# A change to a kernel

A Trainium2 kernel in raw Bass for eight cores. Each change is traced through the code before it is run; then its result is given, and at the end why.

## The inputs

From the reference program:

~~~python
kernel_name = 'mk_seq_postln_d2_jaxref_r8_e6acd0'
~~~

The reference program's inputs, by name, type and shape, before any split over the cores:

~~~text
L0_attn_x: float32 [16, 256, 256]
L0_attn_Wqkv: float32 [768, 256]
L0_attn_Wproj: float32 [256, 256]
L0_ffn_gate_w: float32 [704, 256]
L0_ffn_up_w: float32 [704, 256]
L0_ffn_down_w: float32 [256, 704]
L0_ffn_gate_s: float32 [704]
L0_ffn_up_s: float32 [704]
L0_ffn_down_s: float32 [256]
L1_attn_W_qkv: float32 [8192, 256]
L1_attn_W_z: float32 [4096, 256]
L1_attn_W_a: float32 [32, 256]
L1_attn_W_b: float32 [32, 256]
L1_attn_conv_w: float32 [8192, 1, 4]
L1_attn_A_log: float32 [32]
L1_attn_dt_bias: float32 [32]
L1_attn_norm_w: float32 [128]
L1_attn_W_out: float32 [256, 4096]
L1_ffn_gate_W_packed: int32 [2048, 128]
L1_ffn_gate_scales: float32 [2048, 8]
L1_ffn_up_W_packed: int32 [2048, 128]
L1_ffn_up_scales: float32 [2048, 8]
L1_ffn_down_W_packed: int32 [256, 1024]
L1_ffn_down_scales: float32 [256, 64]
~~~

## The kernel

This version passes the check below. Parts that the changes do not touch are left out, as marked.

~~~python
from contextlib import ExitStack
import concourse.bass as bass
from concourse import mybir
P = 128
F32 = mybir.dt.float32
F32R = mybir.dt.float32r
F16 = mybir.dt.float16
F8 = mybir.dt.float8e4
I32 = mybir.dt.int32
U8 = mybir.dt.uint8
SIGNS = 0x80808080 - (1 << 32)
ALU = mybir.AluOpType
ACT = mybir.ActivationFunctionType
AX = mybir.AxisListType
# ... lines 15 to 70 stand in the diff
    with ExitStack() as ctx:
        def sb(name, shape, dt=F32):
            return ctx.enter_context(nc.sbuf_tensor("sa_" + name, shape, dt))
        bank = ctx.enter_context(nc.psum_tensor("sa_banks", [P, 8, 512], F32))
        w = sb("w_qkv", [P, 2, 768])
        wp = sb("w_proj", [P, 2, 256])
        qz = sb("q_parity", [P, NB, 2, 2, 256])
        kz = sb("k_parity", [P, NB, 2, 2, 256])
        row_of = sb("own_rows", [P, 2])
        minus_of = sb("minus_rows", [P, 2])
        V = sb("v_rows", [P, NB, 2, H, 32])
        S = sb("scores", [P, 4, 384])
        MX = sb("neg_max", [P, NB, 2, 2, 2, P])
        ET = sb("exps", [P, ETS, 2, 512])
        OT = sb("out_sums", [P, 2, 256])
# ... lines 86 to 92 stand in the diff
        s = {k: nc.alloc_semaphore("sa_s_" + k) for k in names}
        ctx.callback(nc.all_engine_barrier)
        ctx.callback(nc.clear_and_free_semaphores, list(s.values()))
        block = ctx.enter_context(nc.Block())
        SUMS, ROWS = 6, 7
        def heads(n):
            b, u = divmod(n, H // 2)
            return b, u // 4, u // 2 % 2, (2 * (u % 2), 2 * (u % 2) + 1)
        def steps(score, turn, weigh, out_turn, out_project, turn_rows, low_rows):
# ... lines 102 to 108 left out
            for j in range(UNITS - LEAD, UNITS + 4):
# ... lines 110 to 114 left out
                elif j == 16:
                    turn_rows(0)
# ... lines 117 to 119 left out
            out_project(1)
            turn_rows(1)
            low_rows(1)
        order = []
        steps(*(lambda i, what=what: order.append((what, i)) for what in "score turn weigh out_turn out_project turn_rows low_rows".split()))
        order = [(what, i) for what, i in order if what != "low_rows" and (what != "weigh" or i < UNITS)]
# ... lines 126 to 131 stand in the diff
                return s["k_kept"], 1
            done = {"score": s["maxed"], "turn": s["biased"], "weigh": s["exps"], "out_turn": s["aoT"], "out_project": s["res"], "turn_rows": norm.s_low}
            return done[order[k][0]], order[k][1] + 1
        @block.sync
        def _(sp):
            sp.dma_start(w[:, :, 0:512], w_qkv[:, :, 0:512]).then_inc(s["qk_loaded"], 16)
            sp.dma_start(XT[:, :, 0:256], xT[:, :, 0:256]).then_inc(s["qk_loaded"], 16)
            for dst, src in constants:
                sp.dma_start(dst, src).then_inc(s["constants"], 16)
            sp.dma_start(w[:, :, 512:768], w_qkv[:, :, 512:768]).then_inc(s["rest_loaded"], 16)
            sp.dma_start(XT[:, :, 256:512], xT[:, :, 256:512]).then_inc(s["rest_loaded"], 16)
            for k in range(unpack.n):
                unpack.sync_load(sp, k)
            sp.dma_start(wp[:, :, :], w_proj).then_inc(s["w_proj"], 16)
            for dst, src in later:
                sp.dma_start(dst, src).then_inc(s_later, 16)
            sp.wait_ge(s_later, 16 * len(later))
        @block.gpsimd
        def _(pool):
            g = nc.gpsimd
            def weigh(j):
                if j < UNITS:
                    pool.wait_ge(s["exps"], j + 1)
                    blocks = ET[:, j % ETS, :, :].rearrange("p i (c r t) -> p (i c) r t", c=2, r=2)[:, :, 0, :]
                    g.affine_select(blocks, blocks, [[0, 4], [1, P]], ALU.is_ge, 0.0, base=0, channel_multiplier=-1).then_inc(s["masked"], 1)
                if j in (1, 3, 5):
# ... lines 158 to 163 stand in the diff
            g.memset(V[:, :, :, :, :], 0.0).then_inc(s["cleared"], 1)
            pool.wait_ge(s["cleared"], 1)
            g.memset(V[:, :, :, :, 16:17], 1.0).then_inc(s["cleared"], 1)
            steps(nothing, nothing, weigh, nothing, out_project, nothing, nothing)
        @block.tensor
        def _(pe):
            t = nc.tensor
            def project(b, k, name, at):
                for ct in range(2):
                    for kk in range(2):
# ... lines 174 to 182 left out
            def score(n):
                b, ct, e, pair = heads(n)
                at = banks("score", n)
                pe.wait_ge(*before("score", n))
# ... lines 187 to 189 left out
                for lo, hi in ((0, P), (P, 256)):
                    for i, j in enumerate(pair):
                        rows = slice(32 * j, 32 * j + 32)
# ... lines 193 to 207 left out
            def turn(k):
# ... lines 209 to 211 left out
                pe.wait_ge(*before("turn", k))
# ... lines 213 to 216 left out
                last.then_inc(s["turned"], 1)
            def cross(n):
                b, ct, e, pair = heads(n)
                at = banks("weigh", n)
                pe.wait_ge(s["biased"], n // 4 + 1)
                pe.wait_ge(*before("weigh", n))
                for k, lo, width in ((0, 0, 256), (1, 256, P)):
                    for i, j in enumerate(pair):
                        rows = slice(32 * j, 32 * j + 32)
# ... lines 226 to 239 left out
            def turn_sums(g):
# ... lines 241 to 247 left out
                last.then_inc(s["rows_turned"], 1)
# ... lines 249 to 255 left out
            def out_turn(b):
                at = banks("out_turn", b)[0]
                pe.wait_ge(s["ao"], 4 * b + 4)
                pe.wait_ge(*before("out_turn", b))
                for ct in range(2):
                    for qt in range(2):
                        o = ct * 256 + qt * P
                        last = t.transpose(bank[:, at, o:o + P], ao[:, qt, ct * P:ct * P + P], c["ident"][:, :])
                last.then_inc(s["ao_turned"], 1)
            def out_project(b):
                at = banks("out_project", b)[0]
                pe.wait_ge(s["aoT"], b + 1)
                pe.wait_ge(*before("out_project", b))
                pe.wait_ge(s["w_proj"], 16)
                for qt in range(2):
                    for ct in range(2):
                        last = t.matmul(bank[:, at, qt * 256:qt * 256 + 256], aoT[:, ct, qt * P:qt * P + P], wp[:, ct, :], start=ct == 0, stop=ct == 1)
# ... lines 273 to 279 stand in the diff
            project(0, 0, "q_done", SUMS)
            project(0, 1, "k_done", ROWS)
            pe.wait_ge(s["constants"], 16 * len(constants))
            steps(score, turn, weigh, out_turn, out_project, turn_rows, low_rows)
        @block.scalar
        def _(act):
            a = nc.scalar
            a.preload_act_table(ACT.Exp)
            def keep_q(b):
                act.wait_ge(s["q_done"], b + 1)
                for e in range(2):
                    a.activation(qz[:, b, :, e, :], bank[:, SUMS, :].rearrange("p (k t) -> p k t", k=2), ACT.Copy, scale=c["parity"][:, e:e + 1]).then_inc(s["q_kept"], 1)
# ... lines 292 to 296 left out
            def keep_v(b, at):
# ... lines 298 to 300 left out
                a.activation(V[:, b, :, :, 0:16], bank[:, at, :].rearrange("p (k h d) -> p k h d", k=2, d=16), ACT.Copy).then_inc(s["v_kept"], 1)
# ... lines 302 to 311 left out
            def weigh(j):
# ... lines 313 to 318 left out
                if j % 2 and 3 <= j <= UNITS + 1:
                    g = (j - 3) // 2
                    act.wait_ge(s["summed"], g + 1)
                    if g >= 2:
                        act.wait_ge(s["rows_turned"], g - 1)
                    a.activation(OT[:, g % 2, :], bank[:, SUMS, 0:256], ACT.Copy).then_inc(s["sums_kept"], 1)
            def out_turn(b):
                act.wait_ge(s["ao_turned"], b + 1)
                if b:
# ... lines 328 to 334 stand in the diff
            keep_q(0)
            steps(score, nothing, weigh, out_turn, nothing, turn_rows, nothing)
        @block.vector
        def _(dve):
            v = nc.vector
            def score(n):
                b, ct, e, pair = heads(n)
                at = banks("score", n)
# ... lines 343 to 351 left out
            def turn(k):
                b, ct = divmod(k, 2)
                dve.wait_ge(s["turned"], k + 1)
                rows = qz[:, b, ct, :, :]
                v.tensor_tensor(rows, bank[:, banks("turn", k)[0], :].rearrange("p (e t) -> p e t", e=2), rows, ALU.add).then_inc(s["biased"], 1)
            def weigh(j):
                if j % 2 and 5 <= j <= UNITS + 3:
                    g = (j - 5) // 2
                    b, ct, e, _ = heads(2 * g)
                    rows = bank[:, ROWS, 0:256].rearrange("p (t j c) -> p t j c", t=2, j=4)
                    dve.wait_ge(s["rows_turned"], g + 1)
                    v.reciprocal(rsum[:, g % 2, :, :], rows[:, :, :, 16]).then_inc(s["rsum"], 1)
# ... lines 364 to 366 left out
                    v.tensor_tensor(ao[:, :, :].rearrange("p t (c j e d) -> p c e t j d", c=2, j=4, e=2)[:, ct, e, :, :, :], rows[:, :, :, 0:16],
                                    rsum[:, g % 2, :, :].unsqueeze(3).to_broadcast([P, 2, 4, 16]), ALU.mult).then_inc(s["ao"], 1)
# ... lines 369 to 371 left out
            def out_project(b):
                if b == 0:
                    dve.wait_ge(s_later, 16 * len(later))
                dve.wait_ge(s["projected"], b + 1)
                rows = X[:, b * 2:b * 2 + 2, :]
                v.tensor_tensor(rows, bank[:, banks("out_project", b)[0], :].rearrange("p (t e) -> p t e", t=2), rows, ALU.add).then_inc(s["res"], 1)
                dve.wait_ge(s["res"], b + 1)
                norm.vector_stats(nc, dve, X, b)
                norm.vector_var(nc, dve, b)
# ... lines 381 to 387 stand in the diff
            v.memset(c["eps6"][:, :], 1e-6)
            v.memset(c["mhalf"][:, :], -0.5)
            dve.wait_ge(s["constants"], 16 * len(constants))
            v.tensor_scalar(row_of[:, :], c["parity"][:, :], -4.0, None, ALU.mult)
            v.tensor_scalar(minus_of[:, :], c["parity"][:, :], 4.0, None, ALU.mult).then_inc(s["parities"], 1)
            v.tensor_copy(c["ident16"][:, :], c["ident"][:, :])
            dve.wait_ge(s["k_done"], 1)
            dve.wait_ge(s["parities"], 1)
            for e in range(2):
                v.tensor_scalar(kz[:, 0, :, e, :], bank[:, ROWS, :].rearrange("p (k t) -> p k t", k=2), row_of[:, e:e + 1], minus_of[:, 1 - e:2 - e],
# ... lines 398 to 404 stand in the diff
    first_col = [sum(sizes[:i]) for i in range(IT)]
    with ExitStack() as ctx:
        def sb(what, shape, dt=F32):
            return ctx.enter_context(nc.sbuf_tensor(f"{name}_{what}", shape, dt))
        bank = ctx.enter_context(nc.psum_tensor(name + "_banks", [P, 8, 512], F32))
        gact = sb("gate_act", [P, 2, 512])
        h = sb("inter", [P, 2, 512])
# ... lines 412 to 426 stand in the diff
        def stored(i):
            o, m = first_col[i], sizes[i]
            if scaled_by is None:
                return wgu[:, :, :, o:o + m].rearrange("p a k n -> p (a k) n"), wd[0:m, i, :]
            return wgu[:, :, :, o:o + m], wd[:, i % 2, i // 2 * 256:i // 2 * 256 + 256]
        def whole(i):
            return stored(i) if scaled_by is None else (guw[:, i % 2, :, :], dnw[:, i % 2, :])
        def rest_of_weights(engine, nc_engine, i):
            m = sizes[i]
            engine.wait_ge(s["w_high"], i + 1)
            if i >= RING:
                engine.wait_ge(s["down"], i - RING + 1)
            gu, dn = whole(i)
            nc_engine.tensor_tensor(wL[:, i % RING, :, 0:m], gu, wH[:, i % RING, :, 0:m], ALU.subtract)
            nc_engine.tensor_tensor(dL[0:m, i % RING, :], dn, dH[0:m, i % RING, :], ALU.subtract).then_inc(s["w_low"], 1)
        @block.gpsimd
        def _(pool):
            g = nc.gpsimd
            for i in range(IT):
# ... lines 446 to 449 left out
                else:
                    if i == 0:
                        pool.wait_ge(s_scales, 16 * 24)
                    if i >= 2:
                        pool.wait_ge(s["w_low"], i - 1)
                    gu, dn = stored(i)
                    o = first_col[i]
                    by = scales[:, 0:2, o:o + P].unsqueeze(2).to_broadcast([P, 2, 2, P])
                    g.tensor_tensor(guw[:, i % 2, :, :].rearrange("p (a k) n -> p a k n", a=2), gu, by, ALU.mult)
                    g.tensor_tensor(dnw[:, i % 2, :], dn, scales[:, 2, i // 2 * 256:i // 2 * 256 + 256], ALU.mult).then_inc(s["w_scaled"], 1)
                    if i == 0:
                        before.gpsimd_rstd(nc, pool, c["mhalf"], 0)
            if ahead is not None:
# ... lines 463 to 469 stand in the diff
                for k in range(2):
                    sp.wait_ge(norm.s_xn, 2 * k + 2)
                    sp.dma_start(out[:, 2 * k:2 * k + 2, :], X[:, 2 * k:2 * k + 2, :]).then_inc(s_stored, 16)
                sp.wait_ge(s_stored, 32)
        @block.tensor
        def _(pe):
            t = nc.tensor
            def down(i):
                m = sizes[i]
                pe.wait_ge(s["h_low"], i + 1)
                for tt in range(4):
                    for k, (a, b) in enumerate(((hH, dH), (hH, dL), (hL, dH))):
                        last = t.matmul(bank[:, 4 + tt, 0:256], a[0:m, i % HRING, tt * P:tt * P + P], b[0:m, i % RING, :],
                                        start=i == 0 and k == 0, stop=i == IT - 1 and k == 2)
                    if i == IT - 1 and tt % 2:
                        last.then_inc(s["down_half"], 1)
                if i < IT - 1:
# ... lines 487 to 493 stand in the diff
                    if i >= 2:
                        pe.wait_ge(s[free], i - 1)
                        if m < P:
                            pe.sem_inc(s["passed"], 1)
                    n = 0
                    for w, x in ((wH, XH), (wH, XL), (wL, XH)) if before is None else ((wH, XH), (wL, XH), (wH, XL)):
                        if w is wL:
                            pe.wait_ge(s["w_low"], i + 1)
                        elif x is XL and before is not None:
                            pe.wait_ge(before.s_low, 1)
                        for kk in range(2):
                            last = t.matmul(bank[0:m, b + i % 2, :], w[:, i % RING, 2 * a + kk, 0:m], x[:, kk, :], start=n == 0, stop=n == 5)
                            n += 1
                    last.then_inc(s[what], 1)
                if i >= LAG:
                    down(i - LAG)
# ... lines 510 to 516 stand in the diff
            def split(i):
                m = sizes[i]
                gu, dn = whole(i)
                if scaled_by is not None:
                    act.wait_ge(s["w_scaled"], i + 1)
                if i >= RING:
                    act.wait_ge(s["down"], i - RING + 1)
                a.activation(wH[:, i % RING, :, 0:m], gu, ACT.Copy)
                a.activation(dH[0:m, i % RING, :], dn, ACT.Copy).then_inc(s["w_high"], 1)
            def high(i):
                m = sizes[i]
                act.wait_ge(s["inter"], i + 1)
                if i >= HRING:
                    act.wait_ge(s["down"], i - HRING + 1)
                a.activation(hH[0:m, i % HRING, :], h[0:m, i % 2, :], ACT.Copy).then_inc(s["h_high"], 1)
# ... lines 532 to 538 stand in the diff
                    act.wait_ge(s["inter"], i - 1)
                scale = whole_scale if gate_scale is None else gate_scale[0:m, i:i + 1]
                a.activation(gact[0:m, i % 2, :], bank[0:m, i % 2, :], func, scale=scale).then_inc(s["gate_kept"], 1)
                if i + 2 < IT:
                    split(i + 2)
                high(i)
                if ahead is not None and i == IT - 2:
                    a.activation(ahead[1], ahead[0], ACT.Copy).then_inc(s["ahead_high"], 1)
# ... lines 547 to 553 stand in the diff
            def low(i):
                m = sizes[i]
                dve.wait_ge(s["h_high"], i + 1)
                if i >= HRING:
                    dve.wait_ge(s["down"], i - HRING + 1)
                v.tensor_tensor(hL[0:m, i % HRING, :], h[0:m, i % 2, :], hH[0:m, i % HRING, :], ALU.subtract).then_inc(s["h_low"], 1)
            if scaled_by is not None:
                before.vector_stats(nc, dve, X, 0)
                before.vector_var(nc, dve, 0)
# ... lines 563 to 566 left out
            for i, m in enumerate(sizes):
                dve.wait_ge(s["gate_kept"], i + 1)
                dve.wait_ge(s["upped"], i + 1)
                if i >= 2:
                    dve.wait_ge(s["h_low"], i - 1)
                dve.sem_inc(s["passed"], 1)
                if up_scale is None:
                    ins = v.scalar_tensor_tensor(h[0:m, i % 2, :], bank[0:m, 2 + i % 2, :], whole_scale, gact[0:m, i % 2, :], ALU.mult, ALU.mult)
                else:
                    ins = v.scalar_tensor_tensor(h[0:m, i % 2, :], bank[0:m, 2 + i % 2, :], up_scale[0:m, i:i + 1], gact[0:m, i % 2, :], ALU.mult, ALU.mult)
                ins.then_inc(s["inter"], 1)
                if scaled_by is not None and i + 2 < IT:
                    rest_of_weights(dve, v, i + 2)
# ... lines 580 to 600 stand in the diff
    def __init__(self, ctx, nc, packed, values):
        self.nc, self.packed, self.n = nc, packed, len(packed)
        self.words = ctx.enter_context(nc.sbuf_tensor("up_words", [P, self.n, 2048], I32))
        self.bytes = ctx.enter_context(nc.sbuf_tensor("up_bytes", [P, self.n, 512], I32))
        self.part = ctx.enter_context(nc.sbuf_tensor("up_parts", [P, 2, 512], I32))
        self.values = values
        names = ["loaded%d" % k for k in range(self.n)] + "joined parts made".split()
        self.s = {k: ctx.enter_context(nc.semaphore("s_up_" + k)) for k in names}
    def sync_load(self, sp, k):
        sp.dma_start(self.words[:, k, :], self.packed[k]).then_inc(self.s[f"loaded{k}"], 16)
# ... lines 611 to 637 left out
class Decays:
    def __init__(self, ctx, nc, c, XT, w_ab, ab_rows, bank, spare, nbeta, NT, scratch):
        self.nc, self.c, self.XT, self.bank, self.nbeta, self.NT = nc, c, XT, bank, nbeta, NT
        self.tmp = spare[:, 0, 0:4 * NT * 32].rearrange("p (k t h) -> p k t h", k=4, t=NT)
        self.cols = spare[:, 1, 0:NT * 32]
        self.turned = ctx.enter_context(nc.sbuf_tensor("decay_rows", [P, P], F32))
        self.w, self.row = w_ab, ab_rows
        self.scratch, self.s_scratch = scratch
        self.s = {k: ctx.enter_context(nc.semaphore("s_ab_" + k)) for k in ("projected", "scalar", "vector", "cast", "turned", "kept")}
        self.ab = bank[:, 0, 0:NT * 64].rearrange("p (t n) -> p t n", n=64)
        self.first = bank[:, 1:3, :].rearrange("p b (j t) -> p (b j) t", j=2)
    def sync_store(self, sp):
        sp.wait_ge(self.s["kept"], 1)
        for tt in range(self.NT):
            sp.dma_start(self.scratch[tt // 2, :, tt % 2, :], self.turned[tt * 32:tt * 32 + 32, :]).then_inc(self.s_scratch, 16)
# ... lines 653 to 668 left out
    def tensor_turn(self, pe):
        self.nc.tensor.transpose(self.bank[:, 3, 0:P], self.cols, self.c["ident"][:, :]).then_inc(self.s["turned"], 1)
    def scalar_row(self, act):
        self.nc.scalar.activation(self.row[:, 2, :], self.row[:, 1, :], ACT.Exp).then_inc(self.s["scalar"], 1)
# ... lines 673 to 683 left out
    def scalar_decays(self, act):
        act.wait_ge(self.s["vector"], 3)
        self.nc.scalar.activation(self.cols.rearrange("p (t h) -> p t h", t=self.NT), self.tmp[:, 1, :, :], ACT.Exp, scale=-1.0).then_inc(self.s["scalar"], 1)
    def scalar_rows(self, act):
        act.wait_ge(self.s["turned"], 1)
        self.nc.scalar.activation(self.turned[:, :], self.bank[:, 3, 0:P], ACT.Copy).then_inc(self.s["kept"], 1)
    def vector_inputs(self, dve):
        dve.wait_ge(self.s["projected"], 1)
        self.nc.vector.tensor_tensor(self.tmp[:, 0, :, :], self.ab[:, :, 0:32], self.row[:, 0, :].unsqueeze(1).to_broadcast([P, self.NT, 32]),
                                     ALU.add).then_inc(self.s["vector"], 1)
    def vector_logs(self, dve):
        v, s, tmp = self.nc.vector, self.s, self.tmp
        dve.wait_ge(s["scalar"], 5)
        v.scalar_tensor_tensor(tmp[:, 0, :, :], tmp[:, 0, :, :], 0.0, tmp[:, 2, :, :], ALU.max, ALU.add).then_inc(s["vector"], 1)
        dve.wait_ge(s["vector"], 2)
        v.tensor_tensor(tmp[:, 1, :, :], tmp[:, 0, :, :], self.row[:, 2, :].unsqueeze(1).to_broadcast([P, self.NT, 32]), ALU.mult).then_inc(s["vector"], 1)
    def vector_beta(self, dve):
        v, s, tmp = self.nc.vector, self.s, self.tmp
        dve.wait_ge(s["scalar"], 4)
        v.tensor_scalar(tmp[:, 3, :, :], tmp[:, 3, :, :], -1.0, -1.0, ALU.mult, ALU.add).then_inc(s["vector"], 1)
        dve.wait_ge(s["vector"], 4)
        v.reciprocal(self.nbeta[:, :, :], tmp[:, 3, :, :]).then_inc(s["vector"], 1)
def linear_attention(nc, c, X, XT, XH, XL, scratch, w_in, w_out, taps, first_loads, MP2, moves, NH, NP):
    N = NH
    NT = 4 * NP
    with ExitStack() as ctx:
        def sb(name, shape, dt=F32):
            return ctx.enter_context(nc.sbuf_tensor(name, shape, dt))
        def sem(name):
            return ctx.enter_context(nc.semaphore(name))
        bank = ctx.enter_context(nc.psum_tensor("delta_banks", [P, 8, 512], F32))
# ... lines 715 to 723 left out
        norm = sb("qk_norm", [P, 8])
# ... lines 725 to 734 left out
        pair = sb("pair_columns", [P, P], F16)
# ... lines 736 to 781 left out
        def packed(x, lv):
# ... lines 783 to 789 left out
        def _(sp):
            for i in range(NH + 3):
# ... lines 792 to 805 left out
                if 0 < i < NH:
                    if i >= 2:
                        sp.wait_ge(s["scanned"], i * 4)
                    sp.dma_start(aspread[:, :, :].rearrange("p (b j) n -> p b (j n)", b=2),
                                 scratch[0][:, 2 * i:2 * i + 2, :, :].rearrange("b j t n -> b (j t n)").unsqueeze(0).to_broadcast([P, 2, 512])).then_inc(s["spread"], 16)
# ... lines 811 to 816 left out
            for dst, src, loaded in moves:
                sp.dma_start(dst, src).then_inc(loaded, 16)
        @block.gpsimd
        def _(pool):
            g = nc.gpsimd
            def seeds(m):
# ... lines 823 to 826 left out
                g.tensor_copy(nbs[:, :, :].rearrange("p t (b j) -> p t b j", b=2),
                              nbeta[:, :, m * 2:m * 2 + 2].rearrange("p (b t) j -> p t b j", t=2)).then_inc(s["cols"], 1)
                pool.wait_ge(s["cols"], m + 1)
# ... lines 830 to 833 left out
            def kqv_low(m):
                pool.wait_ge(s["kqv_high"], m)
                g.tensor_tensor(wL[:, :, :], w[:, :, :], wH[:, :, :], ALU.subtract).then_inc(s["kqv_low"], 1)
            def z_low(m):
                pool.wait_ge(s["z_high"], m + 1)
                g.tensor_tensor(wzL[:, :, :], wz[:, :, :], wzH[:, :, :], ALU.subtract).then_inc(s["z_low"], 1)
            def square(m, which):
# ... lines 841 to 845 left out
                else:
                    pool.wait_ge(decays.s["turned"], 1)
                g.tensor_tensor(sq[:, which, :], cv[:, K + which, :], cv[:, K + which, :], ALU.mult).then_inc(s["sq_done"], 1)
            def rnorm(m, which):
# ... lines 850 to 853 left out
                g.tensor_tensor(rr[:, o:o + 4], norm[:, o:o + 4], c["mhalf"][:, 0:4], ALU.pow).then_inc(s["rnorm"], 1)
            def wo_low(o):
                pool.wait_ge(s["out_high"], o + 1)
                g.tensor_tensor(woL[:, :, :], wo[:, :, :], woH[:, :, :], ALU.subtract).then_inc(s["out_low"], 1)
            def y_low(o):
                pool.wait_ge(s["y_high"], o + 1)
                g.tensor_tensor(yL[:, :, :], yT[:, :, :], yH[:, :, :], ALU.subtract).then_inc(s["y_low"], 1)
            def gain_pow(o):
                pool.wait_ge(s["gain_in"], o + 1)
                g.tensor_tensor(ogp[:, :], og[:, :], c["mhalf"][:, 0:8], ALU.pow).then_inc(s["gain_pow"], 1)
            def scale_rows(o):
                pool.wait_ge(s["gain_done"], o + 1)
                pool.wait_ge(s["y_raw"], o * 2 + 2)
                for t in range(1 if o == N - 1 else 2):
                    rows_t = y[:, t, :].rearrange("p (k d) -> p k d", k=4)
                    g.tensor_tensor(rows_t, rows_t, gain[:, 4 * t:4 * t + 4].unsqueeze(2).to_broadcast([P, 4, P]), ALU.mult).then_inc(s["y_scaled"], 1)
# ... lines 870 to 881 left out
            def front():
                g.memset(pair[:, :], 1.0).then_inc(s["pair"], 1)
                pool.wait_ge(s["pair"], 1)
# ... lines 885 to 895 left out
            def step(n):
                later, ahead, now, solving, output = heads_at(n)
# ... lines 898 to 910 left out
            def drain():
                before, last = N - 2, N - 1
# ... lines 913 to 920 left out
        def _(act):
            a = nc.scalar
            def scale_out(m, ct):
# ... lines 924 to 928 left out
                a.activation(cv[:, ct, :], bank[:, PB[ct], :], ACT.Copy, scale=cw[:, m % 2, ct, 3:4]).then_inc(s["conv_scaled"], 1)
            def kqv_high(m):
                act.wait_ge(s["kqv_loaded"], m * 16)
                act.wait_ge(s["proj"], m * 4)
                a.activation(wH[:, :, :], w[:, :, :], ACT.Copy).then_inc(s["kqv_high"], 1)
            def z_high(m):
# ... lines 935 to 937 left out
                a.activation(wzH[:, :, :], wz[:, :, :], ACT.Copy).then_inc(s["z_high"], 1)
            def wo_high(o):
# ... lines 940 to 942 left out
                a.activation(woH[:, :, :], wo[:, :, :], ACT.Copy).then_inc(s["out_high"], 1)
            def y_high(o):
# ... lines 945 to 947 left out
                a.activation(yH[:, :, :], yT[:, :, :], ACT.Copy).then_inc(s["y_high"], 1)
            def silu(m, ct):
                act.wait_ge(s["conv_done"], m * 4 + ct + 1)
                a.activation(cv[:, ct, :], cv[:, ct, :], ACT.Silu).then_inc(s["silu_done"], 1)
            def norm_of(m, which):
                act.wait_ge(s["ss_done"], m * 2 + which + 1)
                a.activation(norm[:, 4 * which:4 * which + 4], bank[:, PB[which], 0:4], ACT.Identity, bias=c["eps6"][:, 0:1]).then_inc(s["norm_done"], 1)
            def keep_v(m, half):
                act.wait_ge(s["v_turned"], m * 2 + half + 1)
                if m >= 2:
                    act.wait_ge(s["r2_kept" if half else "r1_kept"], m - 1)
# ... lines 959 to 1019 left out
            def step(n):
                later, ahead, now, solving, output = heads_at(n)
# ... lines 1022 to 1058 left out
            def drain():
                before, last = N - 2, N - 1
# ... lines 1061 to 1073 left out
        def _(dve):
# ... lines 1075 to 1084 left out
            def scan(m, k):
# ... lines 1086 to 1091 left out
                by = aspread if m else decays.first
# ... lines 1093 to 1133 left out
            def gated(h, j):
# ... lines 1135 to 1150 left out
            def first_t(n):
# ... lines 1152 to 1154 left out
                v.tensor_tensor(T16[:, :, :].rearrange("p g (k t) -> p (g k) t", k=4), M16[:, :, :].rearrange("p g (k t) -> p (g k) t", k=4),
                                pair[:, :].unsqueeze(1).to_broadcast([P, 8, P]), ALU.mult).then_inc(s["t_first"], 1)
            def residual(h, half):
                dve.wait_ge(s["r2" if half else "r1"], h + 1)
                if half:
                    dve.wait_ge(s["v2_kept"], h + 1)
                v.tensor_tensor(RR[:, :], bank[:, WB, :], VT2[:, h % 2, half, :], ALU.add).then_inc(s["r2_kept" if half else "r1_kept"], 1)
            def solved(h, half):
                dve.wait_ge(s["c2" if half else "c1"], h + 1)
                v.tensor_tensor(W[:, half, :], bank[:, WB, :], W0[:, :], ALU.add).then_inc(s["w2_kept" if half else "w1_kept"], 1)
            def carried(h):
                dve.wait_ge(s["v2"], h + 1)
                rows = VT2[:, h % 2, 1, :]
                v.tensor_tensor(rows, bank[:, WB, :], rows, ALU.add).then_inc(s["v2_kept"], 1)
# ... lines 1169 to 1190 left out
            def step(n):
                later, ahead, now, solving, output = heads_at(n)
# ... lines 1193 to 1231 left out
            def drain():
                before, last = N - 2, N - 1
# ... lines 1234 to 1255 left out
        def _(pe):
# ... lines 1257 to 1280 left out
            def turn_v(m, half):
                pe.wait_ge(s["silu_done"], m * 4 + V1 + 1)
                if m >= 3:
                    pe.wait_ge(s["added"], (m - 3) * 2 + half + 1)
# ... lines 1285 to 1288 left out
            def keys(m, b):
# ... lines 1290 to 1298 left out
                for r, rhs in ((0, kn[:, :]), (1, cv[:, Q, :])):
                    to = keys_bank(m, b, r)
# ... lines 1301 to 1394 left out
            def residual(h, half):
                pe.wait_ge(s["w0b_kept" if half else "w0a_kept"], h + 1)
                pe.wait_ge(s["minus_i"], h + 1)
                products(h, matrix(h, 0, 2 * half), W0, "r2" if half else "r1")
            def correction(h, half):
                pe.wait_ge(s["r2_kept" if half else "r1_kept"], h + 1)
# ... lines 1401 to 1404 left out
            def rows_out(h, half):
                to = rows_bank(h, half)
                if half == 0:
                    pe.wait_ge(s["w2_kept" if to == WB else "w1_kept"], h + 1)
# ... lines 1409 to 1418 left out
            def step(n):
                later, ahead, now, solving, output = heads_at(n)
# ... lines 1421 to 1462 left out
            def drain():
                before, last = N - 2, N - 1
# ... lines 1465 to 1484 left out
def program(nc, a, out, NB=16, NH=16):
    NT = 2 * NB
    with ExitStack() as ctx:
        def sb(name, shape, dt=F32):
            return ctx.enter_context(nc.sbuf_tensor(name, shape, dt))
        X = sb("X", [P, NT, 256])
        XT = sb("XT", [P, 2, NT * P])
        XH, XL = sb("XT_high", [P, 2, NT * P], F32R), sb("XT_low", [P, 2, NT * P], F32R)
# ... lines 1493 to 1496 left out
        s_out = ctx.enter_context(nc.semaphore("s_out"))
        scratch = (nc.dram_tensor("decay_scratch", (NT // 2, 32, 2, P), F32, kind="Internal").ap(), ctx.enter_context(nc.semaphore("s_scratch")))
        s_later = ctx.enter_context(nc.semaphore("s_later"))
# ... lines 1500 to 1502 left out
        w_high, w_low = sb("w_kqv_high", [P, 2, 512], F32R), sb("w_kqv_low", [P, 2, 512], F32R)
        w_ab, ab_rows = sb("w_ab_sb", [P, 2, 64]), sb("ab_rows", [P, 3, 32])
        values = sb("f1_values", [P, 3, 2, 2048], F8)
        with ExitStack() as own:
            def sw(name, shape):
                return own.enter_context(nc.sbuf_tensor(name, shape, F32))
            wgu, wd = sw("f0_wgu", [P, 2, 2, 704]), sw("f0_wd", [P, 6, 256])
            gs, us, ds = sw("f0_gs", [P, 6]), sw("f0_us", [P, 6]), sw("f0_ds", [P, 256])
            later = [(X[:, :, :], a["x"])]
            later += [const(k) for k in ("level", "norm_w")]
            later += [(w_kqv[:, :, :], a["w_in"][0][:, :, 0:512]), (taps[:, 0, :, :], a["taps"][0]), (w_ab[:, :, :], a["w_ab"]),
                      (ab_rows[:, 0:2, :], a["rows"].to_broadcast([P, 2, 32]))]
            later += [(wgu[:, 0, :, :], a["wg0"]), (wgu[:, 1, :, :], a["wu0"]),
# ... lines 1516 to 1523 stand in the diff
            assert (NH - 1) % 3 == 0
            scales = matrices[:, 1:3, :, :, :].rearrange("p a k b t -> p (a k b t)").rearrange("p (m n) -> p m n", m=3)
            s_scales = own.enter_context(nc.semaphore("f1_scales_loaded"))
# ... lines 1527 to 1533 stand in the diff
    def feat(w):
        return w.reshape(-1, 2, 128).transpose(2, 1, 0)
    x = i["L0_attn_x"]
    B = x.shape[0]
    T = B * 256
    xf = x.reshape(T, 256)
    a = {"x": xf.reshape(T // 128, 128, 256).transpose(1, 0, 2), "xT": feat(xf)}
# ... lines 1541 to 1544 left out
    def cols(s):
# ... lines 1546 to 1569 left out
    after = np.where(r[None] > r[:, None], np.float32(1e30), np.float32(0))
# ... lines 1571 to 1587 left out
~~~

## The check

Each version is built for the chip and then run in the instruction-level simulator with its race detector on. The run must end, and the outputs must be finite and agree with the reference within bounds. A version can fail by a data race, a semaphore race, a deadlock, NaN or inf, wrong values, a read of memory that it has not written, or a refusal by the build. The simulator fills memory that was never written with NaN and refuses most reads of bytes that still belong to an earlier tile. The race detector takes semaphore waits and drains, with what follows from them, as order. Queue order serves between TensorE's matmuls and transposes, except in the row-tile case below; on another engine it does not order a compute instruction's write after an earlier compute instruction's read, whatever the distance. It also counts as data races, when nothing orders them, two engines on one PSUM bank and 32-partition quadrant, reads included; two matmuls from different row tiles of one tiling mode into one bank and quadrant; and two Pool instructions in which different Q7 cores both read or both write the same 16 partitions, the cores being counted from each operand's start partition. A wait on an engine's compute instruction covers its earlier compute instructions. Most reads of SBUF or PSUM bytes last written under another tensor's name are refused, padding included.

## Change 1, to the kernel above

~~~diff
--- before.py
+++ after.py
@@ -15,56 +15,61 @@
 LN_EPS = 1e-5
 CORES = 8
 class Norm:
-    def __init__(self, ctx, nc, name, tiles):
+    def __init__(self, ctx, nc, name, tiles, groups=1, strided=False):
         def sb(what, shape):
             return ctx.enter_context(nc.sbuf_tensor(f"{name}_{what}", shape, F32))
-        self.tiles = tiles
-        self.stats = sb("stats", [P, tiles, 6])
-        self.mv = sb("mean_var", [P, tiles, 2])
-        self.var = sb("var_eps", [P, tiles])
-        self.rstd = sb("rstd", [P, tiles])
+        self.tiles, self.groups, self.strided = tiles, groups, strided
+        self.stats = sb("stats", [P, groups, tiles, 6])
+        self.mv = sb("mean_var", [P, groups, tiles, 2])
+        self.var = sb("var_eps", [P, groups, tiles])
+        self.rstd = sb("rstd", [P, groups, tiles])
         names = "var_steps rstd_done xn_done xn_turned high_kept low_kept".split()
         self.s_step, self.s_rstd, self.s_xn, self.s_turned, self.s_high, self.s_low = (ctx.enter_context(nc.semaphore(f"{name}_{n}")) for n in names)
+    def tile(self, u, k):
+        return k * self.groups + u if self.strided else u * self.tiles + k
+    def part(self, columns, u):
+        if self.strided:
+            return columns.rearrange("p a (k g c) -> p (a k) g c", g=self.groups, c=P)[:, :, u, :]
+        n = self.tiles * P
+        return columns[:, :, u * n:u * n + n]
     def vector_stats(self, nc, dve, X, u):
         for k in range(self.tiles):
-            last = nc.vector.bn_stats(self.stats[:, k, :], X[:, u * self.tiles + k, :])
+            last = nc.vector.bn_stats(self.stats[:, u, k, :], X[:, self.tile(u, k), :])
         last.then_inc(self.s_step, 1)
     def vector_var(self, nc, dve, u):
         dve.wait_ge(self.s_step, u * 3 + 1)
         for k in range(self.tiles):
-            last = nc.vector.bn_aggr(self.mv[:, k, :], self.stats[:, k, :])
+            last = nc.vector.bn_aggr(self.mv[:, u, k, :], self.stats[:, u, k, :])
         last.then_inc(self.s_step, 1)
         dve.wait_ge(self.s_step, u * 3 + 2)
-        nc.vector.tensor_scalar(self.var[:, :], self.mv[:, :, 1], LN_EPS, None, ALU.add).then_inc(self.s_step, 1)
+        nc.vector.tensor_scalar(self.var[:, u, :], self.mv[:, u, :, 1], LN_EPS, None, ALU.add).then_inc(self.s_step, 1)
     def gpsimd_rstd(self, nc, pool, mhalf, u):
         pool.wait_ge(self.s_step, u * 3 + 3)
-        nc.gpsimd.tensor_tensor(self.rstd[:, :], self.var[:, :], mhalf[:, 0:self.tiles], ALU.pow).then_inc(self.s_rstd, 1)
+        nc.gpsimd.tensor_tensor(self.rstd[:, u, :], self.var[:, u, :], mhalf[:, 0:self.tiles], ALU.pow).then_inc(self.s_rstd, 1)
     def vector_rows(self, nc, dve, X, u):
         dve.wait_ge(self.s_rstd, u + 1)
         for k in range(self.tiles):
-            row = X[:, u * self.tiles + k, :]
-            nc.vector.tensor_scalar(row, row, self.mv[:, k, 0:1], self.rstd[:, k:k + 1], ALU.subtract, ALU.mult).then_inc(self.s_xn, 1)
-    def tensor(self, nc, pe, X, banks, ident, u, odd_even):
+            row = X[:, self.tile(u, k), :]
+            nc.vector.tensor_scalar(row, row, self.mv[:, u, k, 0:1], self.rstd[:, u, k:k + 1], ALU.subtract, ALU.mult).then_inc(self.s_xn, 1)
+    def tensor(self, nc, pe, X, pair, ident, u, odd_even):
+        to = pair.rearrange("p a (k c) -> p a k c", c=P)
         for k in range(self.tiles):
             pe.wait_ge(self.s_xn, u * self.tiles + k + 1)
             for kk in range(2):
                 cols = slice(kk, 256, 2) if odd_even else slice(kk * P, kk * P + P)
-                last = nc.tensor.transpose(banks[kk][:, k * P:k * P + P], X[:, u * self.tiles + k, cols], ident[:, :])
+                last = nc.tensor.transpose(to[:, kk, k, :], X[:, self.tile(u, k), cols], ident[:, :])
         last.then_inc(self.s_turned, 1)
-    def scalar(self, nc, act, banks, XT, XH, u):
+    def scalar(self, nc, act, pair, XH, u, XT=None):
         act.wait_ge(self.s_turned, u + 1)
-        n = self.tiles * P
-        for kk in range(2):
-            for out in ((XH,) if XT is None else (XT, XH)):
-                last = nc.scalar.activation(out[:, kk, u * n:u * n + n], banks[kk][:, 0:n], ACT.Copy)
-            last.then_inc(self.s_high, 1)
-    def vector_low(self, nc, dve, banks, XH, XL, u):
-        n = self.tiles * P
-        for kk in range(2):
-            dve.wait_ge(self.s_high, u * 2 + kk + 1)
-            last = nc.vector.tensor_tensor(XL[:, kk, u * n:u * n + n], banks[kk][:, 0:n], XH[:, kk, u * n:u * n + n], ALU.subtract)
-        last.then_inc(self.s_low, 1)
-def softmax_attention(nc, c, X, XT, XH, XL, xT, w_qkv, w_proj, NB, constants, later, s_later, packed, values):
+        if XT is not None:
+            nc.scalar.activation(self.part(XT, u), self.turned(pair), ACT.Copy)
+        nc.scalar.activation(self.part(XH, u), self.turned(pair), ACT.Copy).then_inc(self.s_high, 1)
+    def vector_low(self, nc, dve, pair, XH, XL, u):
+        dve.wait_ge(self.s_high, u + 1)
+        nc.vector.tensor_tensor(self.part(XL, u), self.turned(pair), self.part(XH, u), ALU.subtract).then_inc(self.s_low, 1)
+    def turned(self, pair):
+        return pair.rearrange("p a (k c) -> p (a k) c", c=P) if self.strided else pair
+def softmax_attention(nc, c, X, XT, XH, XL, xT, w_qkv, w_proj, NB, constants, later, s_later, packed, values, to_scale):
     H = 16
     UNITS = NB * H // 2
     LEAD, SETS, ETS = 6, 3, 6
@@ -86,7 +91,7 @@
         rsum = sb("rsums", [P, 2, 2, 4])
         ao = sb("out_rows", [P, 2, 256])
         aoT = sb("out_cols", [P, 2, 256])
-        norm = Norm(ctx, nc, "sa_norm", 2)
+        norm = Norm(ctx, nc, "sa_norm", 2, groups=2)
         unpack = Unpack(ctx, nc, packed, values)
         names = ("qk_loaded rest_loaded constants w_proj cleared parities q_done k_done v_done q_kept k_kept v_kept scored maxed turned biased crossed exps masked "
                  "summed sums_kept rows_turned rsum ao ao_turned aoT projected res").split()
@@ -126,6 +131,9 @@
         def banks(what, i):
             k = 2 * (order.index((what, i)) % SETS)
             return k, k + 1
+        def rows_turned(b):
+            k = banks("turn_rows", b)[0]
+            return bank[:, k:k + 2, 0:256]
         def before(what, i):
             k = order.index((what, i)) - SETS
             if k < 0:
@@ -158,6 +166,10 @@
                     unpack.gpsimd_join(pool, j // 2)
             def out_project(b):
                 norm.gpsimd_rstd(nc, pool, c["mhalf"], b)
+                if b == 0:
+                    pool.wait_ge(s_later, 16 * len(later))
+                    for weights, by in to_scale:
+                        g.tensor_tensor(weights, weights, by, ALU.mult)
             def nothing(i):
                 pass
             g.memset(MX[:, :, :, :, :, :], 0.0)
@@ -273,7 +285,7 @@
                 last.then_inc(s["projected"], 1)
             def turn_rows(b):
                 pe.wait_ge(*before("turn_rows", b))
-                norm.tensor(nc, pe, X, [bank[:, k, :] for k in banks("turn_rows", b)], c["ident"], b, False)
+                norm.tensor(nc, pe, X, rows_turned(b), c["ident"], b, False)
             def low_rows(b):
                 pass
             pe.wait_ge(s["qk_loaded"], 32)
@@ -328,7 +340,7 @@
                     act.wait_ge(s["projected"], b)
                 a.activation(aoT[:, :, :], bank[:, banks("out_turn", b)[0], :].rearrange("p (k t) -> p k t", k=2), ACT.Copy).then_inc(s["aoT"], 1)
             def turn_rows(b):
-                norm.scalar(nc, act, [bank[:, k, :] for k in banks("turn_rows", b)], None, XH, b)
+                norm.scalar(nc, act, rows_turned(b), XH, b)
             def nothing(i):
                 pass
             act.wait_ge(s["constants"], 16 * len(constants))
@@ -381,7 +393,7 @@
             def turn_rows(b):
                 norm.vector_rows(nc, dve, X, b)
             def low_rows(b):
-                norm.vector_low(nc, dve, [bank[:, k, :] for k in banks("turn_rows", b)], XH, XL, b)
+                norm.vector_low(nc, dve, rows_turned(b), XH, XL, b)
             def nothing(i):
                 pass
             v.memset(c["one"][:, :], 1.0)
@@ -398,7 +410,7 @@
                                 ALU.mult, ALU.add).then_inc(s["k_kept"], 1)
             dve.wait_ge(s["cleared"], 2)
             steps(score, turn, weigh, nothing, out_project, turn_rows, low_rows)
-def gated_ffn(nc, name, c, X, XT, XH, XL, wgu, wd, scaled_by, sizes, func, gate_scale, up_scale, down_scale, odd_even, out, s_stored, ahead=None):
+def gated_ffn(nc, name, c, X, XT, XH, XL, wgu, wd, scaled_by, sizes, func, gate_scale, up_scale, odd_even, out, s_stored, ahead=None):
     IT = len(sizes)
     LAG, RING, HRING = 2, 4, 3
     whole_scale = 1.0 if scaled_by is None else Unpack.SCALE
@@ -412,15 +424,13 @@
         hH, hL = sb("inter_high", [P, HRING, 512], F32R), sb("inter_low", [P, HRING, 512], F32R)
         wH, wL = sb("gate_up_high", [P, RING, 4, P], F32R), sb("gate_up_low", [P, RING, 4, P], F32R)
         dH, dL = sb("down_high", [P, RING, 256], F32R), sb("down_low", [P, RING, 256], F32R)
-        norm = Norm(ctx, nc, name + "_norm", 4)
-        names = "w_scaled w_high w_low gated upped gate_kept inter h_high h_low down down_half scaled res passed ahead_high".split()
+        norm = Norm(ctx, nc, name + "_norm", 2, groups=2)
+        names = "w_scaled w_high w_low gated upped gate_kept inter h_high h_low down down_half res passed ahead_high".split()
         s = {k: ctx.enter_context(nc.semaphore(f"{name}_s_{k}")) for k in names}
         block = ctx.enter_context(nc.Block())
-        tail_banks = [bank[:, 0, :], bank[:, 1, :]]
+        tail_banks = [bank[:, 2 * u:2 * u + 2, 0:256] for u in range(2)]
         before = Norm(ctx, nc, name + "_before", 4) if scaled_by is not None else None
-        before_banks = [bank[:, 4, :], bank[:, 5, :]]
-        if down_scale is not None:
-            scaled = sb("down_scaled", [P, 4, 256])
+        before_banks = bank[:, 4:6, :]
         if scaled_by is not None:
             scales, s_scales = scaled_by
             guw, dnw = sb("gate_up_weights", [P, 2, 4, P]), sb("down_weights", [P, 2, 256])
@@ -463,7 +473,8 @@
                 whole_w, high_w, low_w = ahead
                 pool.wait_ge(s["ahead_high"], 1)
                 g.tensor_tensor(low_w, whole_w, high_w, ALU.subtract)
-            norm.gpsimd_rstd(nc, pool, c["mhalf"], 0)
+            for u in range(2):
+                norm.gpsimd_rstd(nc, pool, c["mhalf"], u)
         @block.sync
         def _(sp):
             if out is not None:
@@ -487,7 +498,7 @@
                     last.then_inc(s["down"], 1)
             if before is not None:
                 before.tensor(nc, pe, X, before_banks, c["ident"], 0, odd_even)
-                pe.wait_ge(before.s_high, 2)
+                pe.wait_ge(before.s_high, 1)
             for i, m in enumerate(sizes):
                 pe.wait_ge(s["w_high"], i + 1)
                 for a, b, what, free in ((0, 0, "gated", "gate_kept"), (1, 2, "upped", "inter")):
@@ -510,7 +521,8 @@
             for i in range(IT - LAG, IT):
                 down(i)
             if out is None:
-                norm.tensor(nc, pe, X, tail_banks, c["ident"], 0, odd_even)
+                for u in range(2):
+                    norm.tensor(nc, pe, X, tail_banks[u], c["ident"], u, odd_even)
         @block.scalar
         def _(act):
             a = nc.scalar
@@ -532,7 +544,7 @@
             for i in range(2):
                 split(i)
             if before is not None:
-                before.scalar(nc, act, before_banks, None, XH, 0)
+                before.scalar(nc, act, before_banks, XH, 0)
             for i, m in enumerate(sizes):
                 act.wait_ge(s["gated"], i + 1)
                 if i >= 2:
@@ -547,7 +559,8 @@
             if ahead is not None:
                 a.preload_act_table_set("natural_log_exp_and_others")
             if out is None:
-                norm.scalar(nc, act, tail_banks, XT, XH, 0)
+                for u in range(2):
+                    norm.scalar(nc, act, tail_banks[u], XH, u, XT)
         @block.vector
         def _(dve):
             v = nc.vector
@@ -580,21 +593,16 @@
                 low(i)
             for half in range(2):
                 dve.wait_ge(s["down_half"], half + 1)
-                tiles = slice(2 * half, 2 * half + 2)
-                src, rows = bank[:, 4 + 2 * half:6 + 2 * half, 0:256], X[:, tiles, :]
-                if down_scale is not None:
-                    v.tensor_tensor(scaled[:, tiles, :], src, down_scale[:, :].unsqueeze(1).to_broadcast([P, 2, 256]), ALU.mult).then_inc(s["scaled"], 1)
-                    dve.wait_ge(s["scaled"], half + 1)
-                    src = scaled[:, tiles, :]
-                    v.tensor_tensor(rows, src, rows, ALU.add).then_inc(s["res"], 1)
-                else:
-                    v.scalar_tensor_tensor(rows, src, whole_scale, rows, ALU.mult, ALU.add).then_inc(s["res"], 1)
-            dve.wait_ge(s["res"], 2)
-            norm.vector_stats(nc, dve, X, 0)
-            norm.vector_var(nc, dve, 0)
-            norm.vector_rows(nc, dve, X, 0)
+                src, rows = bank[:, 4 + 2 * half:6 + 2 * half, 0:256], X[:, 2 * half:2 * half + 2, :]
+                v.scalar_tensor_tensor(rows, src, whole_scale, rows, ALU.mult, ALU.add).then_inc(s["res"], 1)
+                dve.wait_ge(s["res"], half + 1)
+                norm.vector_stats(nc, dve, X, half)
+                norm.vector_var(nc, dve, half)
+            for half in range(2):
+                norm.vector_rows(nc, dve, X, half)
             if out is None:
-                norm.vector_low(nc, dve, tail_banks, XH, XL, 0)
+                for half in range(2):
+                    norm.vector_low(nc, dve, tail_banks[half], XH, XL, half)
 class Unpack:
     SCALE = 64.0
     OPS = 5
@@ -1516,8 +1524,9 @@
                       (wd[:, 0:5, :], a["wd0"][0:640, :].rearrange("(i p) n -> p i n", p=P)), (wd[0:64, 5, :], a["wd0"][640:704, :]),
                       (gs[:, :], a["gs0"]), (us[:, :], a["us0"]), (ds[:, :], a["ds0"].to_broadcast([P, 256]))]
             softmax_attention(nc, c, X, XT, XH, XL, a["xT"], a["w_qkv0"], a["w_proj0"], NB, [const(k) for k in ("ident", "causal", "parity")], later, s_later,
-                              (a["pg"], a["pu"], a["pd"]), values)
-            gated_ffn(nc, "f0", c, X, XT, XH, XL, wgu, wd, None, [P] * 5 + [64], ACT.Silu, gs, us, ds, False, None, None,
+                              (a["pg"], a["pu"], a["pd"]), values,
+                              [(wd[:, 0:5, :], ds[:, :].unsqueeze(1).to_broadcast([P, 5, 256])), (wd[0:64, 5, :], ds[0:64, :])])
+            gated_ffn(nc, "f0", c, X, XT, XH, XL, wgu, wd, None, [P] * 5 + [64], ACT.Silu, gs, us, False, None, None,
                       ahead=(w_kqv[:, :, :], w_high[:, :, :], w_low[:, :, :]))
         with ExitStack() as own:
             matrices = own.enter_context(nc.sbuf_tensor("delta_matrices", [P, 3, 4, 2, 384], F32))
@@ -1527,7 +1536,7 @@
             moves = [(scales[16 * g:16 * g + 16, k, :], a[n][g:g + 1, :].to_broadcast([16, 2048]), s_scales) for k, n in enumerate(("sg", "su", "sd")) for g in range(8)]
             linear_attention(nc, c, X, XT, XH, XL, scratch, a["w_in"], a["w_out"], a["taps"], (w_kqv, w_high, w_low, taps, w_ab, ab_rows), matrices, moves,
                              NH, NB // 2)
-            gated_ffn(nc, "f1", c, X, XT, XH, XL, values[:, 0:2, :, :], values[:, 2, :, :], (scales, s_scales), [P] * 16, ACT.Gelu_apprx_tanh, None, None, None,
+            gated_ffn(nc, "f1", c, X, XT, XH, XL, values[:, 0:2, :, :], values[:, 2, :, :], (scales, s_scales), [P] * 16, ACT.Gelu_apprx_tanh, None, None,
                       True, out, s_out)
 def _layout(i):
     import numpy as np
~~~

### Trace

**Step 1. The diff, in order.**
- `Norm`: buffers gain a `groups` axis. `tile`, `part` and `turned` are added, with the strided form off in every call. `tensor`, `scalar` and `vector_low` take one `pair` AP, and `s_high` now rises once per group instead of twice.
- Attention: `groups=2`, and `rows_turned(b)` = `bank[:, k:k+2, 0:256]`. Pool's `out_project(0)` waits on `s_later` and multiplies `wd` by `ds` in place.
- `gated_ffn`: `down_scale`, the `scaled` buffer and its semaphore go. The tail norm becomes 2 groups of 2 tiles, in PSUM banks 0-1 and 2-3. `before_banks` becomes banks 4-5 as one AP, and PE waits `before.s_high` 1.
- Tail: Pool, PE, ACT and DVE loop over two groups.
- `program`: `to_scale` is added and the `ds` argument is dropped.

**Step 2. Do the arguments line up?** The f0 call after `ACT.Silu` gives `gs, us, False, None, None, ahead=`. These match `gate_scale, up_scale, odd_even, out, s_stored, ahead`. The f1 call gives `None, None, True, out, s_out`. Both fit. `softmax_attention` gets `values` and then the list. `norm.scalar(nc, act, tail_banks[u], XH, u, XT)` matches `(nc, act, pair, XH, u, XT=None)`.

**Step 3. Shapes.** In attention and in the tail, `pair` is [P,2,256]. The rearrange with c=128 gives k=2, so `to[:, kk, k, :]` is [P,128] for k=0,1. `part(XH, u)` with n=256 covers columns 0:256 and 256:512 of 512 (NT=4), each [P,2,256], equal to `pair`. For `before`, tiles=4, n=512, k=4, and the pair is [P,2,512]. Each transpose stays in one bank. `var[:, u, :]` and `mv[:, u, :, 1]` are both [P,2], and `mhalf[:, 0:2]` matches.

**Step 4. The `s_high` count.** `scalar` increments once, on the XH copy. `vector_low` waits `u + 1`: 1, then 2. For `before`, PE waits 1, which is reachable, where 2 would no longer be. The optional XT copy precedes the XH copy on ACT, and a wait on the later instruction covers it. The DVE read of the banks therefore follows both ACT reads. The `before.vector_low` call itself is in lines left out; its positional signature is unchanged.

**Step 5. Does `down(0)` hit banks 4-5 while they are still being read?** `down(0)` runs at i=2. At i=0, PE has already passed `pe.wait_ge(before.s_low, 1)`, which follows DVE's subtract and, through `s_high`, ACT's copy. The banks are free by then.

**Step 6. `wd` scaling: who loads it, and when?** `later` holds both `wd0` pieces and `ds0`. Pool waits `16 * len(later)`, the full count, so every byte has landed. The first operation takes [P,5,256] with `ds` broadcast, and the second takes `wd[0:64, 5, :]` with `ds[0:64, :]`. Partitions 64-127 of slot 5 were never written and are not read. All operands are SBUF fp32 starting at partition 0, legal for GpSimd. The same Q7 cores serve the same partitions, and the two writes are disjoint.

Can this wait hang? SP's path to the later loads is `dma_start` calls and `unpack.sync_load`, which contains no wait. DVE's `out_project(0)` has already waited for the same count before Pool's `s_step >= 3` can be met. No cycle forms.

**Step 7. Is the scaling visible to f0's `split`?** ACT reads `wd` in the next block. Pool's `gpsimd_rstd` for b=1 is issued after the multiplications and increments `s_rstd`. DVE waits for 2 in `vector_rows(1)`, and that wait covers Pool's earlier instructions. DVE then feeds `s_xn`, PE and `s_turned`, for which ACT waits. ACT is thus ordered after the scaling even without counting the barrier. `stored(i)` reads `wd[0:m, i, :]`, m=64 at i=5: scaled bytes only.

**Step 8. Values.** `ds` varies with the output column n, the last axis of `wd`, so (h·wd)·ds equals h·(wd·ds). It is applied once, since the old multiplication is removed. The f0 residual is `src * 1.0 + rows`. In f1, 64.0 is kept and no down scale was passed before. `src` is the only PSUM tensor input.

**Step 9. Tail on DVE and Pool, by hand.** Half 0: `down_half` 1, residual, `res` 1, stats (`s_step` 1), wait 1, aggregate (2), wait 2, var (3). Half 1: `down_half` 2, residual, wait `res` 2, stats (4), wait 4, aggregate (5), wait 5, var (6). Can Pool's wait for 3 be met by half 1's stats increment? DVE waits on the second `res` before that stats instruction, and this covers the var of half 0, so increment 3 is always var 0. Pool's second wait is 6. Group axes keep stats, mv, var and rstd apart. Each residual read sits in another bank pair (4-5, 6-7) than the one PE may still be writing.

`vector_rows(0)` overwrites X tiles after `vector_var`'s wait showed `bn_stats` finished; half 1 has the wait for 4. `s_xn` goes 1..4. The f1 stores wait for 2 and 4, matching tiles 0:2 and 2:4.

**Step 10. Bank use in f0's tail.** Banks 0-1 were last read by ACT's gate copies and 2-3 by DVE's up products. PE's first transpose waits `s_xn >= 1`. DVE issued that after waiting `gate_kept` for all i and after its own bank reads, so no old reader remains. While PE fills 2-3 for u=1, ACT and DVE work on 0-1. ACT on 2-3 waits `s_turned` 2, DVE on 2-3 waits `s_high` 2, and DVE on 0-1 waits `s_high` 1. PSUM is guarded by bank × quadrant in the Trainium skill's PSUM page, and no two engines share a bank unordered here.

**Step 11. Does the tail deadlock?** DVE finishes both `vector_rows` before either `vector_low`. Pool's rstd needs only `s_step` and, in f0, `ahead_high`, which ACT gives at i = IT-2. PE needs `s_xn`, ACT needs PE, and DVE's low needs ACT. The chain has no loop.

**Step 12. XH, XL overwrites.** PE's gate and up reads precede the `down_half` increments that DVE waited for, and ACT comes after that through `s_xn` and `s_turned`. Norm buffers grow by tens of bytes in attention, while f0 sheds 4 KiB.

**Step 13. Weighing.** No fault was followed to a failure. The riskiest new access is Pool's in-place multiplication of `wd`. It is closed by `pool.wait_ge(s_later, 16 * len(later))` before it and by the later `gpsimd_rstd` increment after it. What risk remains lies in the lines left out that call `Norm`. The forecast is a pass.

Verdict before the run: it passes the check (chance of passing: 90 in 100).

### Result

The version passed the check.

## Why change 1 passed

A near version failed with a data race:

~~~text
PsumBankConflict: PSUM bank conflict (core 0): Activation READ(f0_banks) and the earlier PE WRITE(f0_banks) both use PSUM bank 0, partitions 0-31, and nothing orders them: the earlier instruction is PE instruction #421 and engine Activation is only synchronized with PE instructions through #420.
Prior Instruction I-1077 :  PE Matmult wait:S[f0_norm_xn_done]>=3 out=[dt.float32@f0_banks_set+256:[[4096, 128], [1, 128]]] in=[dt.float32@c_ident_set:[[128, 128], [1, 128]], dt.float32@X_set+512:[[1024, 128], [1, 128]]] start_tensor_calc=True stop_tensor_calc=True is_transpose=True tile_size=(128, 128) tile_position=(0, 0) 
[cut]
~~~

From that version to this one:

~~~diff
--- before.py
+++ after.py
@@ -62,7 +62,7 @@
     def scalar(self, nc, act, pair, XH, u, XT=None):
         act.wait_ge(self.s_turned, u + 1)
-        nc.scalar.activation(self.part(XH, u), self.turned(pair), ACT.Copy).then_inc(self.s_high, 1)
         if XT is not None:
             nc.scalar.activation(self.part(XT, u), self.turned(pair), ACT.Copy)
+        nc.scalar.activation(self.part(XH, u), self.turned(pair), ACT.Copy).then_inc(self.s_high, 1)
     def vector_low(self, nc, dve, pair, XH, XL, u):
         dve.wait_ge(self.s_high, u + 1)
@@ -429,5 +429,5 @@
         s = {k: ctx.enter_context(nc.semaphore(f"{name}_s_{k}")) for k in names}
         block = ctx.enter_context(nc.Block())
-        tail_banks = [bank[:, 0:2, u * 256:u * 256 + 256] for u in range(2)]
+        tail_banks = [bank[:, 2 * u:2 * u + 2, 0:256] for u in range(2)]
         before = Norm(ctx, nc, name + "_before", 4) if scaled_by is not None else None
         before_banks = bank[:, 4:6, :]
~~~

The easiest place to break is f0's tail, where group 1 is transposed while group 0 is still being drained. For u=1, PE waits only for `s_xn` 3 and 4, which come from DVE's `vector_rows(1)`. It never waits for ACT's copies of group 0. ACT waits for `s_turned` 1, which covers PE only through group 0's last transpose. Nothing orders PE's group-1 transposes against ACT's copies of group 0.

`tail_banks = [bank[:, 2 * u:2 * u + 2, 0:256] for u in range(2)]` keeps this right. Group 0 owns banks 0-1 and group 1 owns banks 2-3.

The near version used `bank[:, 0:2, u * 256:u * 256 + 256]`, giving disjoint columns of the same two banks. It also issued the XT copy after the XH copy that increments `s_high`, so DVE's wait did not cover that read of the banks; the message does not report this second difference, which step 4 of the trace checks. The message fits the shared banks: the PE transpose waits for `S[f0_norm_xn_done]>=3` and writes `f0_banks_set+256`, which is column 256 of bank 0 and group 1's first transpose. The Activation read of bank 0 is synchronized only through PE #420, while the transpose is #421. The read is likely one of group 0's copies.

The deciding rule is that two engines may not be in one PSUM bank and quadrant unordered, even at different columns. The message reports it, and the Trainium skill's PSUM page says the same of the chip, where it raises `PSUM_COLLISION`. Neither version was run on a chip.

The trace in hindsight. The forecast was right, and step 10 decided it: it placed PE's group-1 writes in banks 2-3 while ACT and DVE use 0-1, and it named the rule as bank × quadrant. The recounts hold: `s_step` 1 to 6, `s_xn` 1 to 4, and 4 KiB shed. The pass settles, for the checker, the doubt over the in-place `wd` scaling in steps 6 and 7. Steps 4 and 5 rested partly on left-out lines for the `before.vector_low` call, and this run raised no fault there.

To carry over. When one drain of PSUM is split into groups so that PE can fill the next group while ACT or DVE reads the last, check that the groups lie in different banks or that PE waits for the readers. Disjoint columns of one bank do not separate them.
